# A change to a kernel

A Trainium2 kernel in raw Bass. Each change is traced through the code before it is run; then its result is given, and at the end why.

## The inputs

From the reference program:

~~~python
kernel_name = 'mk_gnn_resnorm_d4_gnn_r8_aa80c3'
~~~

The reference program's inputs, by name, type and shape:

~~~text
x: float32 [256, 768]
src: int32 [4352]
dst: int32 [4352]
edge_type_3: int32 [4352]
edge_type_34: int32 [4352]
L0_gnn_query_embs: float32 [8, 64, 768]
L0_gnn_W_rel1: float32 [3, 768, 768]
L0_gnn_W_root1: float32 [768, 768]
L0_gnn_b1: float32 [768]
L0_gnn_W_rel2: float32 [3, 768, 768]
L0_gnn_W_root2: float32 [768, 768]
L0_gnn_b2: float32 [768]
L0_gnn_Wg: float32 [768, 1536]
L0_gnn_bg: float32 [768]
L0_gnn_Wq: float32 [768, 1536]
L0_gnn_bq: float32 [768]
L1_gnn_W: float32 [768, 768]
L1_gnn_b: float32 [768]
L2_gnn_W1: float32 [3, 768, 768]
L2_gnn_q1: float32 [768, 4]
L2_gnn_k1: float32 [768, 4]
L2_gnn_b1: float32 [768]
L2_gnn_W2: float32 [3, 768, 768]
L2_gnn_q2: float32 [768, 1]
L2_gnn_k2: float32 [768, 1]
L2_gnn_b2: float32 [768]
L3_gnn_W_rel: float32 [34, 768, 768]
L3_gnn_W_root: float32 [768, 768]
L3_gnn_b_rgcn: float32 [768]
L3_gnn_W_gcn: float32 [768, 768]
L3_gnn_b_gcn: float32 [768]
~~~

## The kernel

This version passes the check below. Parts that the changes do not touch are left out, as marked.

~~~python
from contextlib import ExitStack
from itertools import product
import concourse.bass as bass
from concourse import mybir
P = 128
F32 = mybir.dt.float32
F32R = mybir.dt.float32r
BF16 = mybir.dt.bfloat16
I32 = mybir.dt.int32
ALU = mybir.AluOpType
ACT = mybir.ActivationFunctionType
AX = mybir.AxisListType
NODES, FEAT, EDGES = 256, 768, 4352
NT = NODES // P
KC = FEAT // P
EC = EDGES // P
HALF = FEAT // 2
# ... lines 18 to 25 left out
def on_pool(n):
    return n % 4 == 2
def in_psum(n):
# ... lines 29 to 34 stand in the diff
    return (n + 1) // 4
R3, R34 = 3, 34
HEADS1 = 4
SLOPE, MASKED = 0.2, 1e30
CAP = 2 * P
THIRD = FEAT // 3
# ... lines 41 to 44 left out
def build(nc, A):
    with ExitStack() as ctx:
        def sb(name, shape, dt=F32):
            return ctx.enter_context(nc.sbuf_tensor(name, shape, dt))
        def sem(name):
            return ctx.enter_context(nc.semaphore(name))
        PS = ctx.enter_context(nc.psum_tensor("PS", [P, 8, 512], F32))
        at_w = (nc.sbuf_base + 63) // 64 * 64
        W = [sb(f"W{i}", [P, KC, FEAT]) for i in range(2)]
        WR = [nc.alloc_sbuf_tensor_at(f"WR{i}", [P, KC, FEAT], F32R, offset=at_w + i * KC * FEAT * 4) for i in range(2)]
        xN, xT = sb("xN", [P, NT, FEAT]), sb("xT", [P, KC, NODES])
        xTR = nc.alloc_sbuf_tensor_at("xTR", [P, KC, NODES], F32R, offset=at_w + (2 * KC + NT) * FEAT * 4)
        at_h = (nc.sbuf_base + 63) // 64 * 64
        hN, hT = sb("hN", [P, NT, FEAT]), sb("hT", [P, KC, NODES])
        biasN = sb("biasN", [P, 6, FEAT])
        S1 = nc.alloc_sbuf_tensor_at("S1", [P, EC, NODES], BF16, offset=at_h)
        SMALL = 16 * 6
        WH = [nc.alloc_sbuf_tensor_at(f"WH{i}", [P, KC, 2, P], F32R, offset=at_h + 1024 * (12 + 6 * i)) for i in range(3)]
        AI = sb("AI", [P, NT, NODES])
        base = (nc.sbuf_base + 63) // 64 * 64
        ctx.enter_context(nc.sbuf_tensor("stretch", [P, 111 * 256], F32))
        def put(name, shape, dt, at):
            return nc.alloc_sbuf_tensor_at(name, shape, dt, offset=base + int(at * 1024))
# ... lines 68 to 72 left out
        ident, ones = sb("ident", [P, P]), sb("ones", [P, P])
        iota1, iotab = sb("iota1", [P, NODES]), sb("iotab", [P, NODES], BF16)
        relid = sb("relid", [P, R34])
        keys = sb("keys", [P, 4, EC], I32)
        keyf = sb("keyf", [P, 4, EC])
        ekey = sb("ekey", [P, 2, EC])
        biasT = sb("biasT", [P, 3, KC])
        qk1 = sb("qk1", [P, KC, 2 * HEADS1])
        qkN = sb("qkN", [P, NT, R3, 2 * HEADS1])
        RC = sb("RC", [P, 2, NODES])
        stats, mv = sb("stats", [P, NT, 2, 6]), sb("mv", [P, NT, 2])
# ... lines 84 to 89 stand in the diff
            v = t[:, at:at + n]
            return v if dt == F32 else v.bitcast(dt)
        QH = [put(f"QH{h}", [P, UNITS, GATE_B, THIRD], F32R, 24 + 24 * h) for h in range(2)]
        SIGS, SIGP = (view(arena, 7936 + 1024 * i, 1024) for i in range(2))
# ... lines 94 to 97 left out
        alphaT = hqT = xT[:]
        qiN = hN
# ... lines 100 to 114 left out
        QKB = view(arena, 4608, 2 * FEAT)
        QKC = QKB.rearrange("p (f c) -> p c f", c=2)
        SEEN = [view(arena, 6144 + FEAT * i, FEAT) for i in range(4)]
        SC = [view(arena, 9216 + 768 * i, 768) for i in range(2)]
# ... lines 119 to 139 left out
        OT = [put(f"OT{j}", [P, 2, P], BF16, 107 + 0.5 * j) for j in range(2)]
# ... lines 141 to 151 left out
        bad, flag = sb("bad", [P, 2]), sb("flag", [P, 1], I32)
        rcs, rcm = sb("rcs", [P, 2, 2]), sb("rcm", [P, 2])
# ... lines 154 to 164 left out
        w_used = sem("w_used")
# ... lines 166 to 171 left out
        ai_ready, deg_summed, dinv_sd, dinv_ready = sem("ai_ready"), sem("deg_summed"), sem("dinv_sd"), sem("dinv_ready")
# ... lines 173 to 180 left out
        aq_summed = sem("aq_summed")
        relu_bias_in, xs1_hi, xs1_ready = sem("relu_bias_in"), sem("xs1_hi"), sem("xs1_ready")
        wr_hi, wr_ready, wr_used = sem("wr_hi"), sem("wr_ready"), sem("wr_used")
# ... lines 184 to 190 stand in the diff
        hs_hi, hs_ready, mt_hi = sem("hs_hi"), sem("hs_ready"), sem("mt_hi")
        wt_hi, wt_ready, wt_used, ts_ready = sem("wt_hi"), sem("wt_ready"), sem("wt_used"), sem("ts_ready")
        xr_copied, xr_turned, xrT_copied = sem("xr_copied"), sem("xr_turned"), sem("xrT_copied")
# ... lines 194 to 201 left out
        enc_done, h1_copied, rel_done = sem("enc_done"), sem("h1_copied"), sem("rel_done")
# ... lines 203 to 213 left out
        gate_w = [WgT[0:FEAT], WqT[0:FEAT], WqT[FEAT:]]
        stream = [WgT[FEAT:], A["W_root1"]] + [A["W_rel1"][r] for r in range(R3)] + gate_w
        stream += [A["W_root2"]] + [A["W_rel2"][r] for r in range(R3)] + gate_w
        stream += [A["L1_W"]] + [A["W1"][r] for r in range(R3)] + [A["W2"][r] for r in range(R3)] + [A["L3_root"]]
        FIRST34 = len(stream)
# ... lines 219 to 221 left out
        def _(sp):
# ... lines 223 to 227 left out
            for m, w in enumerate(stream):
# ... lines 229 to 245 left out
                elif m in (3, 4, 5, 6):
                    sp.wait_ge(wr_used, 3 * (m - 2))
                    sp.sem_inc(w_used, 1)
                else:
                    sp.wait_ge(w_used, m - 1)
                if m == 0:
                    for q in range(3):
                        cols = slice(q * THIRD, (q + 1) * THIRD)
                        sp.dma_start(W[0][:, :, cols], turned(w)[:, :, cols]).then_inc(w_in[0] if q == 2 else first_in[q], 16)
                else:
                    sp.dma_start(W[m % 2][:], turned(w)).then_inc(w_in[m % 2], 16)
            for n in range(2 * R34):
                r, q = divmod(n, 2)
                if n < 4:
                    if q == 0:
                        sp.wait_ge(w_used, FIRST34 - 1 + r)
# ... lines 262 to 264 left out
                sp.dma_start(W[(FIRST34 + r) % 2][:, :, cols], turned(A["L3_rel"][r])[:, :, cols]).then_inc(rel_w_in[r % 2][q], 16)
            m = FIRST34 + R34
            sp.wait_ge(w_lo, 2 * R34 - 2)
            sp.dma_start(W[m % 2][:], turned(A["L3_gcn"])).then_inc(w_in[m % 2], 16)
            for t in range(NT):
                sp.wait_ge(ln_done, 2 * 3 + t + 1)
                sp.dma_start(A["out"][t * P:(t + 1) * P, :], xN[:, t, :]).then_inc(out_done, 16)
            sp.wait_ge(out_done, 16 * NT)
        @block.gpsimd
        def _(pool):
            steps = [0]
            def then(ins):
                steps[0] += 1
                ins.then_inc(pool_step, 1)
                pool.wait_ge(pool_step, steps[0])
# ... lines 280 to 282 left out
            pool.dma_start(biasN[:, 5, :], A["bg"].partition_broadcast(P)).then_inc(bg_in, 16)
# ... lines 284 to 300 left out
            pool.dma_start(xN[:], A["x"].rearrange("(t p) f -> p t f", p=P)).then_inc(x_in, 16)
            pool.dma_start(xT[:], turned(A["xT"])).then_inc(x_in, 16)
            def third_lo_first(w):
                part = third_turned(WR[(1 + w // 3) % 2], w % 3)
                pool.wait_ge(wr_hi, w + 1)
                nc.gpsimd.tensor_tensor(part, third_turned(W[(1 + w // 3) % 2], w % 3), WH[(w + 1) % 3][:].bitcast(F32),
                                        ALU.subtract).then_inc(wr_ready, 1)
# ... lines 308 to 322 left out
            for i, n in enumerate(("b_gcn", "L1_b", "L2_b1", "L2_b2", "b_rgcn")):
                pool.dma_start(biasN[:, i, :], A[n].partition_broadcast(P)).then_inc(small_in, 16)
            for g in range(2):
                pool.wait_ge(hg_ready, GATE_B * (g + 1))
                pool.dma_start(QH[1][64:P], QH[0][64:P]).then_inc(hg_copied, 16)
                for c in range(2, STEPS, 4):
# ... lines 329 to 334 left out
                    nc.gpsimd.tensor_tensor(PRDP[k % 2], SIGP, QD[h], ALU.mult).then_inc(pool_prod, 1)
# ... lines 336 to 341 left out
        def _(pe):
            def weights(m):
                pe.wait_ge(w_in[m % 2], 16 * (m // 2 + 1))
            def keep_busy(count, bank):
                for _ in range(count):
                    pe.matmul(PS[:, bank, 0:NODES], iotab[:, 0:P], iotab[:], start=True, stop=True)
            def natural(bank, T, Wm, first=True, last=True, ready=None, tile_sem=None):
                for t in range(NT):
                    if t and tile_sem:
                        mm.then_inc(tile_sem, 1)
                    for h in range(2):
                        for k in range(KC):
                            if ready and t == h == 0 and k % 2 == 0:
                                ready(k // 2)
                            mm = pe.matmul(PS[:, bank + 2 * t + h, 0:HALF], T[:, k, t * P:(t + 1) * P],
                                           Wm[:, k, h * HALF:(h + 1) * HALF],
                                           start=first and k == 0, stop=last and k == KC - 1, skip_group_check=not first)
                return mm
            def turned_product(bank, T, Wm, first=True, last=True, between=None, ready=None, bank_sem=None):
# ... lines 361 to 433 left out
            def to_turned(bank, N, ready=None):
                for t in range(NT):
                    if ready:
                        ready(t)
                    for k in range(KC):
                        mm = pe.transpose(PS[:, bank + k // 2, (k % 2) * NODES + t * P:(k % 2) * NODES + (t + 1) * P],
                                          N[:, t, k * P:(k + 1) * P], ident[:])
                return mm
# ... lines 442 to 467 left out
            natural3(qT[1], W[0], bank=3, last=True, tiles=[1]).then_inc(w_used, 1)
            pe.wait_ge(qg_ready, 4)
            def first_product(p):
                turn = 0
                T = (TS[0], xTR if p == 0 else TS[1])
# ... lines 473 to 513 left out
            for g in range(2):
# ... lines 515 to 556 left out
                if g:
                    pe.wait_ge(w_used, m0 + 4)
# ... lines 559 to 561 left out
                natural3(hT, W[(m0 + 4) % 2], bank=3, first=True, last=True,
                         ready=lambda j: pe.wait_ge(relu_done, 3 * g + j + 1)).then_inc(w_used, 1)
# ... lines 564 to 602 left out
                turned_product(0, hT, W[(m0 + 5) % 2], between=first_sums, bank_sem=hq_done).then_inc(w_used, 1)
# ... lines 604 to 621 left out
                Wq2 = W[(m0 + 6) % 2]
                def alpha_part(m, ks):
                    for k in ks:
                        mm = pe.matmul(PS[:, m // 2, (m % 2) * NODES:(m % 2 + 1) * NODES], Wq2[:, k, m * P:(m + 1) * P], qiT[:, k, :],
                                       start=k == 0 and m % 2 == 0, stop=k == KC - 1 and m % 2 == 1, skip_group_check=True)
# ... lines 627 to 642 left out
                alpha_part(5, range(KC)).then_inc(w_used, 1)
                pe.wait_ge(gate_part, 3 * g + 2)
                turn_part(1).then_inc(part_turned, 1)
                if g == 1:
                    keep_busy(18, 3)
                    pe.wait_ge(gate_part, 6)
                    turn_part(2).then_inc(part_turned, 1)
# ... lines 650 to 658 stand in the diff
                    at = t * R3 * NT + c
                    mm = pe.transpose(PS[:, at // 4, (at % 4) * P:(at % 4 + 1) * P], CNT[:, c // NT, c % NT, t * P:(t + 1) * P], ident[:])
# ... lines 661 to 681 stand in the diff
                    if j >= 2:
                        pe.wait_ge(xrT_copied, dve_turned(j - 2))
                    for kk in range(2):
# ... lines 685 to 699 left out
            def rows(n, bank, after_second=None):
                for q in range(3):
# ... lines 702 to 705 left out
                    for t in range(NT):
                        at = 3 * t + q
                        for i, (k, (a, b)) in enumerate(product(range(KC), ((0, 0), (1, 0), (0, 1)))):
                            if n % R3 == 0 and at == 0 and i % 6 == 0:
                                pe.wait_ge(ts_ready, n + k // 2 + 1)
                            mm = pe.matmul(PS[:, bank + at // 2, (at % 2) * THIRD:(at % 2 + 1) * THIRD],
                                           TS[a][:, k, t * P:(t + 1) * P], WT[b][w % 2][:, k, :],
                                           start=i == 0 and at in (0, 3, 4), stop=i == 3 * KC - 1 and q == 2, skip_group_check=True)
# ... lines 714 to 718 left out
            to_turned(0, xN, ready=lambda t: pe.wait_ge(ln_done, 2 + t + 1)).then_inc(x_turned, 1)
            u0 = 0
            for l, H in enumerate((HEADS1, 1)):
# ... lines 722 to 778 left out
                if l == 0:
# ... lines 780 to 786 left out
                    mm.then_inc(h_turned, 1)
            keep_busy(18, 7)
            to_turned(0, xN, ready=lambda t: pe.wait_ge(ln_done, 2 * 2 + t + 1)).then_inc(x_turned, 1)
            m = FIRST34 - 1
            weights(m)
            natural(0, xT, W[m % 2], ready=x_ready(2)).then_inc(w_used, 1)
# ... lines 793 to 837 left out
            def scatter(w, last=False):
# ... lines 839 to 843 left out
                for t in range(NT):
                    for part in range(2):
                        mm = pe.matmul(PS[:, 2 * t + q, 0:HALF], CT[j][:, t * P:(t + 1) * P],
                                       YS[part][s % 2][:], start=False, stop=w >= 2 * R34 - 2 and part == 1,
                                       skip_group_check=True)
# ... lines 849 to 872 left out
            with pe.Else():
# ... lines 874 to 876 left out
                def relation(r, j, nxt=True, last=False):
# ... lines 878 to 880 left out
                    aggregate(r + 2 * R3, xN, N34[j])
# ... lines 882 to 886 left out
                    mm = natural(0, MT[j], W[(FIRST34 + j) % 2], first=False, last=last)
# ... lines 888 to 892 left out
                    for j in range(2):
                        relation(i * 2 + j, j)
                relation(R34 - 2, 0)
# ... lines 896 to 911 stand in the diff
                return PS[:, bank:bank + 3, :].rearrange("p b (k n) -> p (b k) n", k=2)
            def counts_copy(n, cnt, bank=4):
                act.wait_ge(cnt_summed, n + 1)
                nc.scalar.copy(cnt, PS[:, bank, :].rearrange("p (s n) -> p s n", s=NT)).then_inc(cnt_copied, 1)
            def mt_copy(n, buf):
                for j in range(3):
                    act.wait_ge(agg_done, n * 3 + (j + 1))
                    nc.scalar.copy(MT[buf][:, 2 * j:2 * j + 2, :], PS[:, 6 + j % 2, :].rearrange("p (k n) -> p k n", k=2)
                                   ).then_inc(mt_copied, 1)
            def third_hi_first(w):
# ... lines 922 to 926 left out
                nc.scalar.copy(WH[(w + 1) % 3][:], third_turned(W[m % 2], w % 3)).then_inc(wr_hi, 1)
# ... lines 928 to 930 left out
            for t in range(NT):
                act.wait_ge(q_done if t == 0 else w_used, 1)
                if t == 0:
                    act.wait_ge(x_in, 32)
                    nc.scalar.copy(TS[0][:], xT[:]).then_inc(xs1_hi, 1)
                for j, h in product(range(2), range(2)):
                    nc.scalar.copy(query_rows(0, t, j, h), query_sums(t, j, h)).then_inc(qg_hi, 1)
# ... lines 938 to 941 left out
            def third_hi_turned(w):
# ... lines 943 to 947 left out
                nc.scalar.copy(WL[0][w % 2][:], third_turned(W[m % 2], w % 3)).then_inc(wl_hi, 1)
            for g in range(2):
# ... lines 950 to 961 left out
                for r in range(R3 if g == 0 else 0):
                    third_hi_first(3 * r + 3)
                    third_hi_first(3 * r + 4)
                    if r == R3 - 1:
                        act.wait_ge(deg_summed, 1)
                        nc.scalar.activation(dinv[:], PS[:, 5, 0:NT], ACT.Sqrt).then_inc(dinv_sd, 1)
# ... lines 968 to 975 left out
                for j in range(3):
# ... lines 977 to 980 left out
                    for m in (2 * j, 2 * j + 1):
                        ins = nc.scalar.activation(hT[:, m, :], PS[:, j, (m % 2) * NODES:(m % 2 + 1) * NODES], ACT.Relu,
                                                   bias=biasT[:, g, m:m + 1])
                    ins.then_inc(relu_done, 1)
                act.wait_ge(w_used, 7 * g + 6)
                for b in range(GATE_B):
                    nc.scalar.copy(node_rows(0, b), tiles3(3)[32 * b:32 * b + 32]).then_inc(hg_hi, 1)
                def hq_copy(j):
                    nc.scalar.copy(hqT[:, 2 * j:2 * j + 2, :], PS[:, j, :].rearrange("p (k n) -> p k n", k=2)).then_inc(hq_copied, 1)
# ... lines 990 to 992 left out
                for c in range(STEPS):
                    if c == 2:
                        act.wait_ge(w_used, 7 * g + 7)
# ... lines 996 to 1016 left out
                for j in range(3):
                    act.wait_ge(aq_summed, 3 * g + j + 1)
                    for m in (2 * j, 2 * j + 1):
                        ins = nc.scalar.activation(alphaT[:, m, :], hqT[:, m, :], ACT.Sigmoid, bias=biasT[:, 2, m:m + 1])
                    ins.then_inc(alpha_done, 1)
                    if g == 0:
                        act.wait_ge(gate_part, j + 1)
                        nc.scalar.copy(TS[0][:, 2 * j:2 * j + 2, :], hT[:, 2 * j:2 * j + 2, :]).then_inc(hs_hi, 1)
            def norm_x(n):
# ... lines 1026 to 1048 stand in the diff
                if q == 0:
                    act.wait_ge(w_in[m % 2], 16 * (m // 2 + 1))
# ... lines 1051 to 1061 stand in the diff
                                   ).then_inc(ts_hi, 1)
            turned_hi(0)
            u0 = 0
            for l, H in enumerate((HEADS1, 1)):
                def rows_out(r):
                    act.wait_ge(wt_used, 3 * (l * R3 + r + 1))
                    nc.scalar.copy(XR[:, r].rearrange("p t f -> p (t f)"),
                                   PS[:, 3 * (r % 2):3 * (r % 2) + 3, :].rearrange("p b n -> p (b n)")).then_inc(xr_copied, 1)
                for r in range(R3):
                    for w in range(9 * l + 3 * r, 9 * l + 3 * r + 3):
# ... lines 1072 to 1075 left out
                        if w == 8:
                            act.wait_ge(xr_turned, 8)
                            nc.scalar.copy(XT[:, 2, 2:4, :], PS[:, 7, :].rearrange("p (k n) -> p k n", k=2)).then_inc(xrT_act, 1)
# ... lines 1079 to 1088 left out
                def scores(u):
# ... lines 1090 to 1093 left out
                    for r in range(R3):
                        ins = nc.scalar.activation(SC[u % 2][:, r * NODES:(r + 1) * NODES],
                                                   PS[:, 4 - h % 2 * 2 + r // 2, (r % 2) * NODES:(r % 2 + 1) * NODES], ACT.Identity,
                                                   bias=qkN[:, t, r, h:h + 1])
                    ins.then_inc(score_done, 1)
# ... lines 1099 to 1103 left out
                for u in range(u0, u0 + 2 * H):
# ... lines 1105 to 1109 left out
                    nc.scalar.activation(EX[u % 2], SC[u % 2], ACT.Exp, bias=nmax[:, u % 8:u % 8 + 1], scale=-1.0).then_inc(exp_done, 1)
# ... lines 1111 to 1114 left out
                if l == 0:
                    for t in range(NT):
                        act.wait_ge(elu_min, t + 1)
                        nc.scalar.activation(xT[:, 3 * t:3 * t + 3, :], MT[0][:, 3 * t:3 * t + 3, :], ACT.Exp).then_inc(elu_exp, 1)
                    act.wait_ge(h_turned, 1)
# ... lines 1120 to 1122 left out
            def weight_hi(w):
# ... lines 1124 to 1129 left out
                nc.scalar.copy(WS[0][w % 3][:], W[(FIRST34 + r) % 2][:, :, q * HALF:(q + 1) * HALF]).then_inc(w_hi, 1)
            def counts_hi(p):
# ... lines 1132 to 1134 left out
                nc.scalar.copy(BB[:], PS[:, 7, :]).then_inc(bb_ready, 1)
# ... lines 1136 to 1152 left out
            with act.If(overflow < 1):
                nc.scalar.copy(XS[0][:], xN[:]).then_inc(xs_hi, 1)
# ... lines 1155 to 1173 left out
            with act.Else():
# ... lines 1175 to 1180 left out
                    mt_copy(r + 2 * R3, j)
                with act.Fori(0, LOOP34) as i:
                    for j in range(2):
# ... lines 1184 to 1193 stand in the diff
            steps = [0]
            def then(ins):
                steps[0] += 1
                ins.then_inc(dve_step, 1)
                dve.wait_ge(dve_step, steps[0])
            V = nc.vector
            def onehot(out, key):
                for c in range(EC):
                    ins = V.tensor_scalar(out[:, c, :], iotab[:], key[:, c:c + 1], None, ALU.is_equal)
                return ins
# ... lines 1204 to 1206 left out
            then(V.tensor_scalar(keyf[:, 0:2, :], keyf[:, 0:2, :], 1.0, None, ALU.add))
            dve.wait_ge(consts, 1)
            then(V.scalar_tensor_tensor(out=ekey[:, 0, :], in0=keyf[:, 2, :], scalar=1.5, in1=keyf[:, 1, :], op0=ALU.is_lt, op1=ALU.mult))
            then(V.tensor_scalar(ekey[:, 1, :], keyf[:, 2, :], STEP - 1.0, 1.0, ALU.mult, ALU.add))
            for c in range(EC):
                V.tensor_scalar(S1[:, c, :], iotab[:], keyf[:, 0, c:c + 1], None, ALU.is_equal)
                V.tensor_scalar(E[1][:, c, :], iotab[:], ekey[:, 0, c:c + 1], ekey[:, 1, c:c + 1], ALU.is_equal, ALU.mult
                                ).then_inc(chunk_ready, 1)
            dve.wait_ge(chunk_ready, EC)
            for h in range(2):
# ... lines 1217 to 1219 left out
                then(V.tensor_scalar(NRM[:, 0], both, STEP / 4, 1.0 / STEP, ALU.subtract, ALU.mult))
                then(V.tensor_scalar(high, NRM[:, 0], ROUND, ROUND, ALU.add, ALU.subtract))
                then(V.scalar_tensor_tensor(out=low, in0=high, scalar=-STEP, in1=both, op0=ALU.mult, op1=ALU.add))
            V.tensor_tensor(CNT[:, 0], CNT[:, 0], NRM[:, 1], ALU.add).then_inc(cnt_copied, 1)
            V.tensor_tensor(CNT[:, 1], CNT[:, 1], NRM[:, 2], ALU.add).then_inc(cnt_copied, 1)
# ... lines 1225 to 1233 left out
            def query_lo(t):
                for j, h in product(range(2), range(2)):
                    dve.wait_ge(qg_hi, 4 * t + 2 * j + h + 1)
                    V.tensor_tensor(query_rows(1, t, j, h), query_sums(t, j, h), query_rows(0, t, j, h).bitcast(F32),
                                    ALU.subtract).then_inc(qg_ready, 1)
            def sums_lo_first(r):
                for j in range(3):
                    dve.wait_ge(mt_hi, 3 * r + j + 1)
                    V.tensor_tensor(TS[1][:, 2 * j:2 * j + 2, :], PS[:, 6 + j % 2, :].rearrange("p (k n) -> p k n", k=2),
                                    TS[0][:, 2 * j:2 * j + 2, :].bitcast(F32), ALU.subtract).then_inc(mt_copied, 1)
# ... lines 1244 to 1247 left out
            V.tensor_tensor(xTR[:], xT[:], TS[0][:].bitcast(F32), ALU.subtract).then_inc(xs1_ready, 1)
# ... lines 1249 to 1255 left out
            V.tensor_tensor_scan(RUN, KEEP, OH.rearrange("p r c -> p (r c)"), 0.0, ALU.mult, ALU.add).then_inc(run_ready, 1)
# ... lines 1257 to 1260 left out
            for s in range(NT):
                ins = V.tensor_tensor(AI[:, s, s * P:(s + 1) * P], AI[:, s, s * P:(s + 1) * P], ident[:], ALU.add)
            ins.then_inc(ai_ready, 1)
# ... lines 1264 to 1286 left out
            V.scalar_tensor_tensor(out=bad[0:R34, 0:1], in0=bad[0:R34, 1:2], scalar=float(CAP), in1=bad[0:R34, 0:1],
                                   op0=ALU.is_gt, op1=ALU.add).then_inc(bad_ready, 1)
            dve.wait_ge(rel_in, 16)
            V.tensor_scalar(RELT[:], RELT[:], 1.0, pidx1[0:R34, 0:1], ALU.add, ALU.is_equal).then_inc(relt_ready, 1)
# ... lines 1291 to 1298 left out
            V.reciprocal(dinv[:], dinv[:]).then_inc(dinv_ready, 1)
            for c in range(EC):
                if c % 2 == 0:
                    dve.wait_ge(rows_looked, c // 2 + 1)
                V.tensor_tensor_reduce(E[1][:, c, :], PS[:, 3 + c // 2 % 3, (c % 2) * NODES:(c % 2 + 1) * NODES], E[1][:, c, :],
                                       1.0, 0.0, ALU.mult, ALU.add, t34f[:, 2, c:c + 1]).then_inc(slot_found, 1)
# ... lines 1305 to 1313 left out
            def third_lo_turned(w):
                dve.wait_ge(wl_hi, w + 1)
                V.tensor_tensor(WL[1][w % 2][:], third_turned(W[(8 + w // 3) % 2], w % 3), WL[0][w % 2][:].bitcast(F32),
                                ALU.subtract).then_inc(wl_ready, 1)
                if w % 3 == 2:
                    dve.wait_ge(wl_ready, w + 1)
                    dve.sem_inc(w_used, 1)
            for g in range(2):
                for b in range(GATE_B):
                    dve.wait_ge(hg_hi, GATE_B * g + b + 1)
                    V.tensor_tensor(node_rows(1, b), tiles3(3)[32 * b:32 * b + 32], node_rows(0, b).bitcast(F32),
                                    ALU.subtract).then_inc(hg_ready, 1)
# ... lines 1326 to 1333 left out
                for c in range(STEPS):
# ... lines 1335 to 1344 left out
                    V.tensor_tensor(PRD[k % 4], sig, QD[h], ALU.mult).then_inc(prod_done, 1)
# ... lines 1346 to 1359 left out
                for j in range(3):
# ... lines 1361 to 1363 left out
                    else:
                        dve.wait_ge(w_used, 7 * g + 8)
# ... lines 1366 to 1369 left out
                    V.tensor_tensor(hT[:, ks, :], hT[:, ks, :], tanhT[:, ks], ALU.add).then_inc(gate_part, 1)
                    if g == 0:
                        dve.wait_ge(hs_hi, j + 1)
                        V.tensor_tensor(TS[1][:, ks, :], hT[:, ks, :], TS[0][:, ks, :].bitcast(F32), ALU.subtract).then_inc(hs_ready, 1)
                rest = PS[:, 5, :].rearrange("p (t f) -> p t f", t=NT)
                if g == 0:
# ... lines 1376 to 1379 left out
                    V.tensor_copy(hN[:, :, 512:FEAT], rest).then_inc(hN_ready, 1)
                else:
                    dve.wait_ge(part_turned, 3)
                    for t in range(NT):
                        then(V.tensor_tensor(xN[:, t, 0:512], PS[:, 6 + t, :], xN[:, t, 0:512], ALU.add))
                        V.bn_stats(stats[:, t, 0, :], xN[:, t, 0:HALF])
                    dve.wait_ge(part_turned, 4)
                    then(V.tensor_tensor(xN[:, :, 512:FEAT], rest, xN[:, :, 512:FEAT], ALU.add))
                    for t in range(NT):
                        ins = V.bn_stats(stats[:, t, 1, :], xN[:, t, HALF:FEAT])
                    then(ins)
                if g == 0:
                    for p in range(R3 + 1):
# ... lines 1393 to 1395 left out
                        for j in range(3):
                            if p < R3:
                                dve.wait_ge(mt_hi, 3 * (R3 + p) + j + 1)
                                V.tensor_tensor(TS[1][:, 2 * j:2 * j + 2, :], PS[:, 6 + j % 2, :].rearrange("p (k n) -> p k n", k=2),
                                                TS[0][:, 2 * j:2 * j + 2, :].bitcast(F32), ALU.subtract).then_inc(mt_copied, 1)
                        if p < R3:
                            third_lo_turned(3 * p + 4)
            def row_stats(t):
                for h in range(2):
                    ins = V.bn_stats(stats[:, t, h, :], xN[:, t, h * HALF:(h + 1) * HALF])
                then(ins)
            def normalise(n):
                for t in range(NT):
                    ins = V.bn_aggr(mv[:, t, :], stats[:, t, :, :])
# ... lines 1410 to 1432 stand in the diff
                n, q = divmod(w, 3)
                dve.wait_ge(wt_hi, w + 1)
                V.tensor_tensor(WT[1][w % 2][:], W[n % 2][:, :, q * THIRD:(q + 1) * THIRD], WT[0][w % 2][:].bitcast(F32),
                                ALU.subtract).then_inc(wt_ready, 1)
                if q == 2:
                    dve.wait_ge(wt_ready, w + 1)
                    dve.sem_inc(w_used, 1)
            def rows_lo_turned(l):
                for i in range(3):
                    dve.wait_ge(ts_hi, 3 * l + i + 1)
                    V.tensor_tensor(TS[1][:, 2 * i:2 * i + 2, :], PS[:, 4 * l + i, :].rearrange("p (k n) -> p k n", k=2),
                                    TS[0][:, 2 * i:2 * i + 2, :].bitcast(F32), ALU.subtract).then_inc(ts_ready, 1)
# ... lines 1445 to 1448 left out
            V.tensor_scalar(NM, CN, 0.5, MASKED, ALU.is_lt, ALU.mult).then_inc(cn_ready, 1)
            dve.wait_ge(cn_ready, 1)
            u0 = 0
            for l, (H, bias) in enumerate(((HEADS1, 2), (1, 3))):
                if l == 1:
                    dve.wait_ge(qkb_in, 16)
                    then(V.tensor_scalar(QKB, QKB, -1.0, None, ALU.mult))
# ... lines 1456 to 1489 left out
                if l == 0:
                    dve.wait_ge(qk_done, 1)
                    V.tensor_scalar(qkN[:], PS[:, 3, 0:NT * R3 * 2 * H].rearrange("p (t r h) -> p t r h", t=NT, r=R3),
                                    -1.0, None, ALU.mult).then_inc(qkn_copied, 1)
# ... lines 1494 to 1500 left out
                def head_out(u):
# ... lines 1502 to 1504 left out
                    V.scalar_tensor_tensor(out=hN[:, t, cols], in0=PS[:, u % 2, 0:FEAT // H], scalar=zinv[:, u:u + 1],
                                           in1=biasN[:, bias, cols], op0=ALU.mult, op1=ALU.add).then_inc(evicted, 1)
                def elu(t):
                    flat = lambda a: a.rearrange("p a b -> p (a b)")
                    dve.wait_ge(evicted, 2 * H - 1 + t)
                    V.tensor_scalar(flat(MT[0][:, 3 * t:3 * t + 3, :]), hN[:, t, :], 0.0, None, ALU.min).then_inc(elu_min, 1)
                    then(V.tensor_scalar(hN[:, t, :], hN[:, t, :], 0.0, -1.0, ALU.max, ALU.add))
                    dve.wait_ge(elu_exp, t + 1)
                    V.tensor_tensor(hN[:, t, :], hN[:, t, :], flat(xT[:, 3 * t:3 * t + 3, :]), ALU.add).then_inc(att_done, 1)
                row_max(u0)
                for u in range(u0, u0 + 2 * H):
# ... lines 1516 to 1519 left out
                    V.tensor_tensor_reduce(EX[u % 2], EX[u % 2], CN[:, (u - u0) % NT, :], 1.0, 1e-16, ALU.mult, ALU.add,
# ... lines 1521 to 1530 left out
                else:
                    for t in range(NT):
                        for part in range(2):
                            dve.wait_ge(att_sum, u0 + 2 * t + part + 1)
                            xv = xN[:, t, part * HALF:(part + 1) * HALF]
                            then(V.scalar_tensor_tensor(out=xv, in0=PS[:, 2 * t + part, 0:HALF], scalar=zinv[:, t:t + 1], in1=xv,
                                                        op0=ALU.mult, op1=ALU.add))
                            ins = V.bn_stats(stats[:, t, part, :], xv)
# ... lines 1539 to 1546 stand in the diff
                r, q = divmod(w, 2)
                dve.wait_ge(w_hi, w + 1)
                V.tensor_tensor(WS[1][w % 3][:], W[(FIRST34 + r) % 2][:, :, q * HALF:(q + 1) * HALF], WS[0][w % 3][:].bitcast(F32),
                                ALU.subtract).then_inc(w_lo, 1)
            def pair_onehots(p, j):
                if p and j == 0:
                    dve.wait_ge(c_done, p)
                for e in range(2):
                    key = KS[:, 4 * p + 2 * j + e, :]
                    V.tensor_scalar(OS[j][:, e, :], iotab[:], key[:, 0:1], None, ALU.is_equal)
                    ins = V.tensor_scalar(OT[j][:, e, :], iotab[:, 0:P], key[:, 1:2], None, ALU.is_equal)
                if j == 1:
                    ins.then_inc(oh_ready, 1)
# ... lines 1560 to 1569 left out
            def sums_lo(p, i):
                dve.wait_ge(ms_hi, 3 * p + i + 1)
                V.tensor_tensor(MS[1][p % 2][:, 2 * i:2 * i + 2, :], PS[:, 6 + i % 2, :].rearrange("p (k n) -> p k n", k=2),
                                MS[0][p % 2][:, 2 * i:2 * i + 2, :].bitcast(F32), ALU.subtract).then_inc(ms_ready, 1)
            def rows_lo(w):
                p, s = divmod(w, 4)
                dve.wait_ge(y_hi, w + 1)
                V.scalar_tensor_tensor(out=YS[1][s % 2][:], in0=PS[:, 4 + s % 2, 0:HALF], scalar=rcs[:, p % 2, s // 2:s // 2 + 1],
                                       in1=YS[0][s % 2][:].bitcast(F32), op0=ALU.mult, op1=ALU.subtract).then_inc(y_ready, 1)
# ... lines 1579 to 1586 left out
            def normalise34(r, j):
# ... lines 1588 to 1593 left out
                V.tensor_tensor(N34[j], A34[j], RC[:, 1, :].unsqueeze(1).to_broadcast([P, NT, NODES]), ALU.mult).then_inc(nrm_ready, 1)
            dve.wait_ge(slots_in, 16)
            overflow = dve.value_load(flag[0:1, 0:1])
            with dve.If(overflow < 1):
# ... lines 1598 to 1600 left out
                V.tensor_tensor(XS[1][:], xN[:], XS[0][:].bitcast(F32), ALU.subtract).then_inc(xs_ready, 1)
# ... lines 1602 to 1626 left out
            with dve.Else():
                onehot(S1L[:], keyf[:, 0, :]).then_inc(s1_ready, 1)
                onehot34(0, slice(0, 1), 1)
                with dve.Fori(0, LOOP34) as i:
                    for j in range(2):
                        onehot34(i * 2 + (j + 1), bass.ds(i * 2 + (j + 1), 1), j)
                        normalise34(i * 2 + j, j)
# ... lines 1634 to 1645 stand in the diff
    "x": ("x", None), "xT": ("x", "T"), "qU": ("L0_gnn_query_embs", "units"), "qT": ("L0_gnn_query_embs", "rowsT"),
    "src": ("src", None), "dst": ("dst", None), "t3": ("edge_type_3", None), "t34": ("edge_type_34", None),
    "W_rel1": ("L0_gnn_W_rel1", None), "W_root1": ("L0_gnn_W_root1", None), "b1": ("L0_gnn_b1", None),
# ... lines 1649 to 1680 left out
~~~

## The check

Each version is built for the chip and then run in the instruction-level simulator with its race detector on. The run must end, and the outputs must be finite and agree with the reference within bounds. A version can fail by a data race, a semaphore race, a deadlock, NaN or inf, wrong values, a read of memory that it has not written, or a refusal by the build. The simulator fills memory that was never written with NaN and refuses most reads of bytes that still belong to an earlier tile.

## Change 1, to the kernel above

~~~diff
--- before.py
+++ after.py
@@ -29,6 +29,8 @@
     return n % 2 == 1
 def at_banks(n):
     return 2 * ((n + 2) % 3)
+def sums_bank(n):
+    return 0 if n == 1 else 4
 def by_dve(n):
     return n - (n + 1) // 4
 def by_pool(n):
@@ -84,6 +86,8 @@
         sd, rstd = sb("sd", [P, NT]), sb("rstd", [P, NT])
         eps = sb("eps", [P, 1])
         dinv = sb("dinv", [P, NT])
+        scaled_rstd = sb("scaled_rstd", [P, NT])
+        BR = nc.alloc_sbuf_tensor_at("BR", [P, NT, FEAT], F32, offset=at_w + (2 * KC + NT) * FEAT * 4)
         nmax, first_exp = sb("nmax", [P, 8]), sb("first_exp", [P, 1])
         zsum, zinv = sb("zsum", [P, 8]), sb("zinv", [P, 8])
         def view(t, at, n, dt=F32):
@@ -184,7 +188,8 @@
         hq_done, hq_copied, aq_done = sem("hq_done"), sem("hq_copied"), sem("aq_done")
         h_turned, hN_ready = sem("h_turned"), sem("hN_ready")
         var_ready, sd_ready, ln_done, x_turned, xT_ready = (sem(n) for n in ("var_ready", "sd_ready", "ln_done", "x_turned", "xT_ready"))
-        gcn_scaled, gcn_sum = sem("gcn_scaled"), sem("gcn_sum")
+        gcn_scaled, gcn_sum, gcn_act, gcn_dve = sem("gcn_scaled"), sem("gcn_sum"), sem("gcn_act"), sem("gcn_dve")
+        bias_scaled = sem("bias_scaled")
         cn_turned, cn_copied, cn_ready = sem("cn_turned"), sem("cn_copied"), sem("cn_ready")
         rows_done, xT_dve, hT_act, hT_dve, evicted = (sem(n) for n in ("rows_done", "xT_dve", "hT_act", "hT_dve", "evicted"))
         wl_hi, wl_ready, wl_used = sem("wl_hi"), sem("wl_ready"), sem("wl_used")
@@ -650,9 +655,9 @@
             def x_ready(n):
                 def ready(j):
                     if j == 1:
-                        pe.wait_ge(xT_dve, n)
+                        pe.wait_ge(xT_dve, n - 1)
                     else:
-                        pe.wait_ge(xT_ready, 2 * n - 1 + j // 2)
+                        pe.wait_ge(xT_ready, 2 * n - 3 + j // 2)
                 return ready
             for t in range(NT):
                 for c in range(R3 * NT):
@@ -661,21 +666,26 @@
             mm.then_inc(cn_turned, 1)
             keep_busy(28, 3)
             pe.wait_ge(cn_copied, 1)
-            to_turned(0, xN, ready=lambda t: pe.wait_ge(ln_done, t + 1)).then_inc(x_turned, 1)
+            def gcn_sums(n):
+                for s in range(NT):
+                    pe.wait_ge(gcn_scaled, 2 * n - 1 + s)
+                    for k in range(KC):
+                        mm = pe.matmul(PS[:, sums_bank(n) + k // 2, (k % 2) * NODES:(k % 2 + 1) * NODES], hN[:, s, k * P:(k + 1) * P], AI[:, s, :],
+                                       start=s == 0 and k % 2 == 0, stop=s == NT - 1 and k % 2 == 1, skip_group_check=True)
+                        if s == NT - 1 and k % 2:
+                            mm.then_inc(gcn_sum, 1)
+            def sums_ready(n):
+                def ready(j):
+                    if j == 1:
+                        pe.wait_ge(gcn_dve, n)
+                    else:
+                        pe.wait_ge(gcn_act, 2 * n - 1 + j // 2)
+                return ready
+            gcn_sums(1)
             m = 15
             weights(m)
-            natural(4, xT, W[m % 2], ready=x_ready(1), tile_sem=rows_done).then_inc(w_used, 1)
-            def gcn_aggregate(n):
-                for s in range(NT):
-                    pe.wait_ge(gcn_scaled, 2 * n - 1 + s)
-                    for t in range(NT):
-                        for h in range(2):
-                            mm = pe.matmul(PS[:, 2 * t + h, 0:HALF], AI[:, s, t * P:(t + 1) * P],
-                                           hN[:, s, h * HALF:(h + 1) * HALF], start=s == 0, stop=s == NT - 1)
-                        if s == NT - 1:
-                            mm.then_inc(gcn_sum, 1)
-            gcn_aggregate(1)
-            keep_busy(26, 7)
+            natural(4, hT, W[m % 2], ready=sums_ready(1), tile_sem=rows_done).then_inc(w_used, 1)
+            keep_busy(26, 3)
             def turn_rows(r):
                 pe.wait_ge(xr_copied, r + 1)
                 for j in range(3 * r, 3 * r + 3):
@@ -896,16 +906,10 @@
                 relation(R34 - 1, 1, nxt=False, last=True)
                 pe.wait_ge(rel_done, R34 + 2)
                 pe.sem_inc(enc_done, 1)
-            to_turned(4, hN, ready=lambda t: pe.wait_ge(h1_copied, t + 1)).then_inc(h_turned, 1)
-            def h_ready(j):
-                if j == 1:
-                    pe.wait_ge(hT_dve, 1)
-                else:
-                    pe.wait_ge(hT_act, j // 2 + 1)
+            gcn_sums(2)
             m = FIRST34 + R34
             pe.wait_ge(w_in[m % 2], 16 * (FIRST34 // 2 + 1))
-            natural(4, hT, W[m % 2], ready=h_ready, tile_sem=rows_done).then_inc(w_used, 1)
-            gcn_aggregate(2)
+            natural(0, hT, W[m % 2], ready=sums_ready(2), tile_sem=rows_done).then_inc(w_used, 1)
         @block.scalar
         def _(act):
             def turned_out(bank):
@@ -1026,23 +1030,17 @@
                 act.wait_ge(var_ready, n)
                 nc.scalar.activation(sd[:], mv[:, :, 1], ACT.Sqrt, bias=eps[:, 0:1]).then_inc(sd_ready, 1)
             def turn_x(n):
-                act.wait_ge(x_turned, n)
+                act.wait_ge(x_turned, n - 1)
                 for j in (0, 2):
                     nc.scalar.copy(xT[:, 2 * j:2 * j + 2, :], PS[:, j, :].rearrange("p (k n) -> p k n", k=2)).then_inc(xT_ready, 1)
-            def scale_rows(n):
-                for t in range(NT):
-                    if t == 0:
-                        act.wait_ge(rows_done, n)
-                        if n == 1:
-                            act.wait_ge(dinv_ready, 1)
-                    else:
-                        act.wait_ge(w_used, 16 if n == 1 else FIRST34 + 1)
-                    nc.scalar.activation(hN[:, t, :].rearrange("p (h f) -> p h f", h=2), PS[:, 4 + 2 * t:6 + 2 * t, 0:HALF],
-                                         ACT.Copy, scale=dinv[:, t:t + 1]).then_inc(gcn_scaled, 1)
+            def sums_out(n):
+                for j in (0, 2):
+                    act.wait_ge(gcn_sum, 3 * n - 2 + j)
+                    nc.scalar.copy(hT[:, 2 * j:2 * j + 2, :], PS[:, sums_bank(n) + j, :].rearrange("p (k n) -> p k n", k=2)).then_inc(gcn_act, 1)
             act.wait_ge(cn_turned, 1)
             nc.scalar.copy(CN.rearrange("p t c -> p (t c)"), PS[:, 0:3, :].rearrange("p b n -> p (b n)")).then_inc(cn_copied, 1)
             norm_x(1)
-            turn_x(1)
+            sums_out(1)
             def third_hi(w):
                 n, q = divmod(w, 3)
                 m = 16 + n
@@ -1051,11 +1049,10 @@
                 if w >= 2:
                     act.wait_ge(wt_used, w - 1)
                 nc.scalar.copy(WT[0][w % 2][:], W[m % 2][:, :, q * THIRD:(q + 1) * THIRD]).then_inc(wt_hi, 1)
-            scale_rows(1)
             third_hi(0)
             third_hi(1)
             norm_x(2)
-            act.wait_ge(x_turned, 2)
+            act.wait_ge(x_turned, 1)
             def turned_hi(bank):
                 for i in range(3):
                     nc.scalar.copy(TS[0][:, 2 * i:2 * i + 2, :], PS[:, bank + i, :].rearrange("p (k n) -> p k n", k=2)
@@ -1184,10 +1181,7 @@
                         relation(i * 2 + j, j)
                 relation(R34 - 2, 0)
                 relation(R34 - 1, 1, nxt=False)
-            act.wait_ge(h_turned, 2)
-            for j in (0, 2):
-                nc.scalar.copy(hT[:, 2 * j:2 * j + 2, :], PS[:, 4 + j, :].rearrange("p (k n) -> p k n", k=2)).then_inc(hT_act, 1)
-            scale_rows(2)
+            sums_out(2)
             norm_x(4)
         @block.vector
         def _(dve):
@@ -1410,23 +1404,34 @@
                 ins.then_inc(var_ready, 1)
                 dve.wait_ge(sd_ready, n)
                 then(V.reciprocal(rstd[:], sd[:]))
+                if n == 1:
+                    dve.wait_ge(dinv_ready, 1)
+                    then(V.tensor_tensor(scaled_rstd[:], rstd[:], dinv[:], ALU.mult))
+                    for t in range(NT):
+                        V.tensor_scalar(hN[:, t, :], xN[:, t, :], mv[:, t, 0:1], scaled_rstd[:, t:t + 1], ALU.subtract, ALU.mult
+                                        ).then_inc(gcn_scaled, 1)
                 for t in range(NT):
                     V.tensor_scalar(xN[:, t, :], xN[:, t, :], mv[:, t, 0:1], rstd[:, t:t + 1], ALU.subtract, ALU.mult).then_inc(ln_done, 1)
                 dve.wait_ge(ln_done, 2 * n)
+            def middle_sums(n):
+                dve.wait_ge(gcn_sum, 3 * n - 1)
+                V.tensor_copy(hT[:, 2:4, :], PS[:, sums_bank(n) + 1, :].rearrange("p (k n) -> p k n", k=2)).then_inc(gcn_dve, 1)
             def gcn_out(n, bias):
                 then(V.tensor_tensor(xN[:], xN[:], biasN[:, bias, :].unsqueeze(1).to_broadcast([P, NT, FEAT]), ALU.add))
                 for t in range(NT):
-                    dve.wait_ge(gcn_sum, 2 * n - 1 + t)
+                    if t == 0:
+                        dve.wait_ge(rows_done, n)
+                    else:
+                        dve.wait_ge(w_used, 16 if n == 1 else FIRST34 + 1)
                     xv = xN[:, t, :].rearrange("p (h f) -> p h f", h=2)
-                    then(V.scalar_tensor_tensor(out=xv, in0=PS[:, 2 * t:2 * t + 2, 0:HALF], scalar=dinv[:, t:t + 1], in1=xv,
+                    then(V.scalar_tensor_tensor(out=xv, in0=PS[:, 4 - sums_bank(n) + 2 * t:6 - sums_bank(n) + 2 * t, 0:HALF], scalar=dinv[:, t:t + 1], in1=xv,
                                                 op0=ALU.mult, op1=ALU.add))
                     row_stats(t)
             def middle_copy(n):
                 V.tensor_copy(xT[:, 2:4, :], PS[:, 1, :].rearrange("p (k n) -> p k n", k=2)).then_inc(xT_dve, 1)
             dve.wait_ge(small_in, SMALL)
             normalise(1)
-            dve.wait_ge(x_turned, 1)
-            middle_copy(1)
+            middle_sums(1)
             gcn_out(1, 1)
             normalise(2)
             def third_lo(w):
@@ -1539,8 +1544,8 @@
                     then(ins)
                 u0 += 2 * H
             normalise(3)
-            dve.wait_ge(x_turned, 3)
-            middle_copy(2)
+            dve.wait_ge(x_turned, 2)
+            middle_copy(1)
             def weight_lo(w):
                 if w >= 2 * R34:
                     return
@@ -1634,12 +1639,17 @@
                 onehot34(R34 - 1, slice(R34 - 1, R34), 0)
                 normalise34(R34 - 2, 0)
                 normalise34(R34 - 1, 1)
+            dve.wait_ge(w_used, FIRST34)
+            for t in range(NT):
+                ins = V.tensor_scalar(BR[:, t, :], biasN[:, 4, :], dinv[:, t:t + 1], None, ALU.mult)
+            ins.then_inc(bias_scaled, 1)
             dve.wait_ge(enc_done, 1)
+            dve.wait_ge(bias_scaled, 1)
             for t in range(NT):
-                V.tensor_tensor(hN[:, t, :].rearrange("p (h f) -> p h f", h=2), PS[:, 2 * t:2 * t + 2, 0:HALF],
-                                biasN[:, 4, :].rearrange("p (h f) -> p h f", h=2), ALU.add).then_inc(h1_copied, 1)
-            dve.wait_ge(h_turned, 2)
-            V.tensor_copy(hT[:, 2:4, :], PS[:, 5, :].rearrange("p (k n) -> p k n", k=2)).then_inc(hT_dve, 1)
+                V.scalar_tensor_tensor(out=hN[:, t, :].rearrange("p (h f) -> p h f", h=2), in0=PS[:, 2 * t:2 * t + 2, 0:HALF],
+                                       scalar=dinv[:, t:t + 1], in1=BR[:, t, :].rearrange("p (h f) -> p h f", h=2),
+                                       op0=ALU.mult, op1=ALU.add).then_inc(gcn_scaled, 1)
+            middle_sums(2)
             gcn_out(2, 0)
             normalise(4)
 _IN = {
~~~

### Trace

1. Hunks in order.
- `sums_bank(n)`: 0 for n=1, otherwise 4.
- `scaled_rstd` [P,2]; `BR` [P,2,768] F32 at `at_w + (2*KC+NT)*FEAT*4`.
- Semaphores `gcn_act`, `gcn_dve`, `bias_scaled`.
- `x_ready` thresholds drop by one round.
- PE: first `to_turned`, `natural(4, xT…)` and `gcn_aggregate` go; `gcn_sums(1)`, then `natural(4, hT…)`; `keep_busy(26)` moves from bank 7 to bank 3.
- PE tail: transpose and `h_ready` go; `gcn_sums(2)`, then `natural(0, hT…)`.
- ACT: `scale_rows` replaced by `sums_out`, `turn_x(1)` dropped, `x_turned` waits lowered; the tail likewise.
- DVE: `normalise(1)` writes `hN`; `middle_sums`; `gcn_out` waits and banks; `middle_copy(1)`; the tail builds `BR` and a scaled `hN`.

2. Algebra. The old order was `dinv·AIᵀ(dinv·(xW))`. The new one scales rows first: `scaled_rstd = rstd*dinv`, `hN=(x-mean)*scaled_rstd`. A matmul with lhsT `hN[:, s, k*P:…]` (K=128 nodes, M=128 features) and rhs `AI[:, s, :]` (N=256) gives out[f,n]=Σ hN[s,f]·AI[s,n], the turned form of the old out[t,f]. The Trainium skill's `lhsT.T @ rhs` confirms it. `natural` on `hT` then multiplies by W, and `gcn_out` multiplies by `dinv[:, t]`. For n=2, `PS*dinv + BR` with `BR = biasN[4]*dinv` equals dinv·(enc+b_rgcn). Same function.

3. Accumulation in `gcn_sums(1)`. k=0 writes bank 0 cols 0..255 with start; k=1 writes cols 256..511 without. Does k=1 add to stale data? The start at k=0 cleared the bits of the whole 2 KiB bank, so k=1 overwrites. Banks 1 and 2 behave alike at k=2 and k=4. At s=1 nothing starts, so all chunks add. Each output is 256 columns in one bank.

4. Counts. `gcn_sum` increments at s=1, k=1,3,5: values 1,2,3, then 4,5,6. `sums_out(1)` waits 3-2+0=1 and 3; `middle_sums(1)` waits 2; n=2 waits 4, 6 and 5. `gcn_act` gives 1,2 then 3,4; `sums_ready(1)` waits 1 and 2 with `gcn_dve` 1; `sums_ready(2)` waits 3, 4 and 2. `gcn_scaled` reaches 2 in `normalise(1)` and 4 in the tail; PE waits 1,2 and 3,4. `rows_done` is one per `natural`, waited as 1 and 2. All agree.

5. Renumbered `x_turned`. The remaining transposes make it 1 (after `ln_done` 3,4) and 2 (after 5,6). ACT waits 1 before `turned_hi(0)`; DVE waits 2. The `turn_x` call for the third norm is left out. The old DVE wait of 3 implies an argument of 3, which now waits 2. `x_ready(2)` needs `xT_dve` 1 and `xT_ready` 1 and 2; one `middle_copy` and one `turn_x` supply them. `ln_done` itself still gains two per norm, so the output waits 7 and 8 hold.

6. DVE in `normalise(1)`. `scaled_rstd` reads `rstd` after `then`, and `dinv` after `dinv_ready`, which DVE itself raised earlier. `hN` reads `scaled_rstd` after `then`. It reads `xN` before the in-place write, and `elu` has the same read-then-write with no wait between. Could a reader of the old `hN` (alias `qiN`) still run? DVE passed `part_turned` 4, and PE matmuls complete in program order, so PE reads issued before it are done.

7. PSUM in the first stage. `cn_copied` orders ACT's read of banks 0..2 before `gcn_sums(1)` writes them. ACT reads bank 0 while PE writes bank 1: different banks. `natural(4…)` writes banks 4..7; earlier DVE reads of 5,6,7 precede `gcn_scaled`. `gcn_out` reads `4-0+2t`: banks 4,5 after `rows_done` 1, and 6,7 after `w_used` 16. Would the filler collide? It moved to bank 3, which nobody reads there, as the old filler of bank 7 would have met the reads. The next PE write to banks 0..2 waits `ln_done` 3, past DVE's copy, and PE itself waited `gcn_act` 2.

8. `hT`. ACT and DVE write it after `gcn_sum`, which follows all earlier PE uses of it, including the turned parts. They write disjoint chunks (0,1,4,5 and 2,3). PE reads each pair behind its own wait.

9. ACT's `third_hi(0)` now starts after `gcn_sum` 3 instead of after `w_used` 16. It reads `W[0]` (m=16) behind `w_in` and writes `WT`, whose placement is left out. The remaining concurrent work is `natural` on `hT` and `W[1]`, plus DVE on `xN`, `hT`, `biasN`, none in the stretch as printed. No conflict shows.

10. `BR` aliasing. The offset is 14*3072=43008 past `at_w`: W takes 36864, `xN` 6144, so it is exactly `xT`, 6144 bytes for both. Who reads `xT` last? The L3_root `natural(0, xT…)`, m=22, whose increment makes `w_used` 23=`FIRST34`. DVE waits for that before writing. The next increment (24) lies after `gcn_sums(2)`, which needs this DVE code, so 23 is unambiguous. DVE then waits `bias_scaled` before reading; both tiles precede that increment in the FIFO. Nothing printed in the relation-34 part touches `xT`; some lines there are left out.

11. The tail's banks. DVE reads 0..3 after `enc_done`; `gcn_sums(2)` writes 4..6, the same banks as the removed transpose. `natural(0…)` writes 0..3 only after `gcn_scaled` 4, when DVE has read both tiles. `gcn_out(2)` reads `0+2t` after `rows_done` 2 and `w_used` 24. The removed `h1_copied`, `h_turned` 2 and `hT_act` waits go together with their increments.

12. Deadlock. DVE scales, PE sums, ACT and DVE copy, PE multiplies, DVE evicts: no cycle. In ACT, `norm_x(1)` precedes `sums_out(1)`; in DVE, `BR` needs only PE's earlier product.

13. Legality. Each new VectorE op has at most one PSUM input, `[P,1]` fp32 scalars and fp32 output; ScalarE copies are fp32 PSUM to SBUF. `hN` and `AI` are both fp32. SBUF grows by a padded 8 bytes.

14. Weighing. No printed line yields a fault. The riskiest access is `BR` over `xT`, closed by `dve.wait_ge(w_used, FIRST34)`; the remaining doubt lies in left-out placements. The forecast is a pass.

Verdict before the run: it passes the check (chance of passing: 88 in 100).

### Result

The version passed the check.

## Why change 1 passed

A near version failed with a data race:

~~~text
PsumBankConflict: PSUM bank conflict (core 0): PE WRITE(PS) and the earlier DVE READ(PS) both use PSUM bank 2, partitions 0-31, and nothing orders them: the earlier instruction is DVE instruction #1074 and engine PE is only synchronized with DVE instructions through #1073.
[cut]
~~~

From that version to this one (the hunks that bear on the fault; 3 others are left out):

~~~diff
--- before.py
+++ after.py
@@ -30,4 +30,6 @@
 def at_banks(n):
     return 2 * ((n + 2) % 3)
+def sums_bank(n):
+    return 0 if n == 1 else 4
 def by_dve(n):
     return n - (n + 1) // 4
@@ -669,5 +671,5 @@
                     pe.wait_ge(gcn_scaled, 2 * n - 1 + s)
                     for k in range(KC):
-                        mm = pe.matmul(PS[:, k // 2, (k % 2) * NODES:(k % 2 + 1) * NODES], hN[:, s, k * P:(k + 1) * P], AI[:, s, :],
+                        mm = pe.matmul(PS[:, sums_bank(n) + k // 2, (k % 2) * NODES:(k % 2 + 1) * NODES], hN[:, s, k * P:(k + 1) * P], AI[:, s, :],
                                        start=s == 0 and k % 2 == 0, stop=s == NT - 1 and k % 2 == 1, skip_group_check=True)
                         if s == NT - 1 and k % 2:
@@ -908,5 +910,5 @@
             m = FIRST34 + R34
             pe.wait_ge(w_in[m % 2], 16 * (FIRST34 // 2 + 1))
-            natural(4, hT, W[m % 2], ready=sums_ready(2), tile_sem=rows_done).then_inc(w_used, 1)
+            natural(0, hT, W[m % 2], ready=sums_ready(2), tile_sem=rows_done).then_inc(w_used, 1)
         @block.scalar
         def _(act):
~~~

The easiest place to break is the tail. DVE evicts the encoder sums with `in0=PS[:, 2 * t:2 * t + 2, 0:HALF]`: tile 0 reads banks 0 and 1, tile 1 reads banks 2 and 3, and each then increments `gcn_scaled`. PE's `gcn_sums(2)` waits only `2 * n - 1 + s`, so at s=0 it starts at 3, with tile 0 done and tile 1 possibly still reading.

In the near version the sums went to `PS[:, k // 2, ...]`. At s=0, k=4 writes bank 2, and no wait covers tile 1's read. The message matches: PE write against DVE read on bank 2, with PE synchronized through #1073 and the reader #1074. That these are tiles 0 and 1 is likely; the message gives no source lines.

`return 0 if n == 1 else 4` moves the second round to banks 4 to 6, away from both reads. `natural(0, hT, ...)` then takes banks 0 to 3, but `sums_ready(2)` needs the copies of finished sums, which need s=1 and so `gcn_scaled` at 4. Round 1 can keep bank 0: its `hN` is built from `xN` in SBUF.

The deciding rule is the message's. The Trainium skill's PSUM page agrees: guard by bank and quadrant, since the hardware does not arbitrate.

The trace in hindsight. Step 11 decided it: tail reads in banks 0 to 3, sums in 4 to 6, and `natural(0…)` only after `gcn_scaled` 4. It did not spell out that s=0 starts at 3 while tile 1 still reads banks 2 and 3, which is why the bank choice matters. The last step ranked `BR` over `xT` as riskiest; its arithmetic recounts (43008 = 36864 + 6144, `FIRST34` = 23), but the near run broke elsewhere.

Steps 9 and 10 rested on left-out placements and relation lines, step 5 on a left-out `turn_x` call. Step 11 did not trace earlier ACT and DVE reads of banks 4 to 6. The pass settles these in the simulator for the path it ran; a chip run is not run.

To carry over. When a per-tile semaphore lets PE start after the first tile is evicted from PSUM, check that the banks PE writes from that first step are disjoint from the banks later tiles are still being read from.
